# A change to a kernel

A Trainium2 kernel in raw Bass. Each change is traced through the code before it is run; then its result is given, and at the end why.

## The inputs

From the reference program:

~~~python
kernel_name = 'mk_cond_resid_d4_seqx_r4_5d671f'
~~~

The reference program's inputs, by name, type and shape:

~~~text
x: float32 [128, 64, 1024]
cond_128: float32 [128, 128]
fside_S_0: float32 [64]
L0_cond_weight: float32 [64, 16, 9]
L0_cond_c_weight: float32 [64, 128]
L1_cond_W0: float32 [128, 128]
L1_cond_b0: float32 [128]
L1_cond_W1: float32 [128, 128]
L1_cond_b1: float32 [128]
L1_cond_W2: float32 [128, 8]
L1_cond_b2: float32 [8]
L1_cond_weight: float32 [8, 64, 64, 1]
L1_cond_bias_k: float32 [8, 64]
L2_cond_W0: float32 [128, 128]
L2_cond_b0: float32 [128]
L2_cond_W1: float32 [128, 128]
L2_cond_b1: float32 [128]
L2_cond_W2: float32 [128, 8]
L2_cond_b2: float32 [8]
L2_cond_weight: float32 [8, 64, 64, 1]
L2_cond_bias_k: float32 [8, 64]
L3_cond_W0: float32 [128, 128]
L3_cond_b0: float32 [128]
L3_cond_W1: float32 [128, 128]
L3_cond_b1: float32 [128]
L3_cond_W2: float32 [128, 8]
L3_cond_b2: float32 [8]
L3_cond_weight: float32 [8, 64, 64, 1]
L3_cond_bias_k: float32 [8, 64]
~~~

## The kernel

This version passes the check below. Parts that the changes do not touch are left out, as marked.

~~~python
from contextlib import ExitStack
import numpy as np
import concourse.bass as bass
from concourse import mybir
F32 = mybir.dt.float32
F32R = mybir.dt.float32r
ALU = mybir.AluOpType
ACT = mybir.ActivationFunctionType
AX_X = mybir.AxisListType.X
B, C, L = 128, 64, 1024
G, CG = 4, 16
TAPS, PAD = 9, 4
PH = 8
J = L // PH
QP = PH // 2
JX = J + 1
S = 4
NQ = B // S
PR = S // 2
D = 128
K = 8
KR = K + 1
PARTS = 4
NL = 3
N = S * J
NH = C // 2
NG = 4
TG = NH // NG
NTAB = NL * TG
BIAS_TURNS = (5, 13)
BIAS_PRODUCTS = (7, 15)
CONV_AFTER = {3: (1, 0), 6: (1, 1), 9: (1, 2), 12: (1, 3), 16: (2, 0), 20: (2, 1)}
CH = 12
CW = NL * NH * 2 * C // CH
NET = dict(cond=B, w0=NL * D, b01=2 * NL, cw=C, fcol=1, w1=NL * D, w2=NL * K)
KEPT = dict(ident=128, parity=2)
ROW = dict(frow=C, b2=NL * K)
TOEP = dict(toep=2 * G * 128, eye_tap=2 * 128)
def columns(tile, widths):
    out, at = {}, 0
    for name, n in widths.items():
        out[name] = tile[:, at:at + n]
        at += n
    return out
def cond_resid_kernel(nc, x_h, net_h, kept_h, row_h, toep_h, mixrow_h, mats_h, out_h):
    with ExitStack() as ctx:
        def sb(name, shape, dt=F32):
            return ctx.enter_context(nc.sbuf_tensor(name, shape, dt))
        def sem(name):
            return ctx.enter_context(nc.semaphore(name))
        bank = [ctx.enter_context(nc.psum_tensor(f"bank{i}", [128, 512], F32)) for i in range(8)]
        conv_ps, mix_ps = bank[0:4], bank[4:6]
        pair_ps, comp_ps = bank[6], bank[7]
        table = [sb(f"table{n}", [128, B // 2, C]) for n in range(NL)]
        early = columns(table[2][:].rearrange("p b c -> p (b c)"), dict(net=sum(NET.values()), mixrow=NL * K * C))
        net = early["net"]
        mixrow = early["mixrow"][0:C + 1].rearrange("p (n m) -> p n m", n=NL)
        kept = sb("kept", [128, sum(KEPT.values())])
        row = sb("row", [1, sum(ROW.values())])
        part = columns(net, NET)
        cond, cw = part["cond"], part["cw"]
        ident, parity = columns(kept, KEPT).values()
        w0, w1, w2 = (part[n].rearrange("p (n m) -> p n m", n=NL) for n in ("w0", "w1", "w2"))
        b01 = part["b01"].rearrange("p (t n) -> p t n", t=2)
        fcol = part["fcol"][0:C, :]
        frow, b2 = columns(row, ROW).values()
        toep_hi = sb("toep_hi", [128, 2, G, 128], F32R)
        toep_lo = sb("toep_lo", [128, 2, G, 128], F32R)
        mixtab = sb("mixtab", [128, NL, NH, 2 * C], F32R)
        ones = sb("ones", [1, B])
        top = sb("top", [B, NL])
        expo = sb("expo", [B, NL, K])
        total = sb("total", [B, NL])
        recip = sb("recip", [B, NL])
        att = sb("att", [B, NL, K])
# ... lines 76 to 78 left out
        vrow = sb("vrow", [B, C])
        vcol = sb("vcol", [C + 1, B])
# ... lines 81 to 86 left out
        out_sb = sb("out_sb", [128, 2, S, QP * J])
        y_sb, y_hi, y_lo = (mixtab[:, n].rearrange("p (r h s) j -> p r h s j", r=2, h=QP) for n in range(NL))
        y_sb = y_sb.bitcast(F32)
        mats = x_sb[:, 1].rearrange("p g s j -> p (g s j)")[0:KR * CH, 0:CW]
        mats_hi = conv_sb[:, 1].rearrange("p g n -> p (g n)")[0:KR * CH, 0:CW].bitcast(F32R)
        mats_lo = out_sb[:, 0].rearrange("p s n -> p (s n)")[0:KR * CH, 0:CW].bitcast(F32R)
        second = columns(out_sb[:, 1].rearrange("p s n -> p (s n)"), dict(TOEP, hid1=NL * B, hid2=NL * B))
        toep, eye_tap = second["toep"], second["eye_tap"]
        toep_all = out_sb[:, 1].rearrange("p s n -> p (s n)")[:, 0:sum(TOEP.values())]
        hid1, hid2 = (second[n].rearrange("p (n b) -> p n b", n=NL) for n in ("hid1", "hid2"))
        a1_pair = sb("a1_pair", [128, 2, PR, C])
# ... lines 98 to 100 left out
        mix_f = sb("mix_f", [128, S * G, 2, CG])
        mix_hi = sb("mix_hi", [128, 2, S, 128], F32R)
        mix_lo = sb("mix_lo", [128, 2, S, 128], F32R)
        net_in, kept_in, toep_in, mats_in, mixrow_in, tab_in = (
            sem(n) for n in ("net_in", "kept_in", "toep_in", "mats_in", "mixrow_in", "tab_in"))
        mats_hi_set, mats_lo_set, parts_zero, parts_set = (
            sem(n) for n in ("mats_hi_set", "mats_lo_set", "parts_zero", "parts_set"))
        mixtab_zero = sem("mixtab_zero")
        x_in = [sem("x_in0"), sem("x_in1")]
        stored = [sem("stored0"), sem("stored1")]
        ones_set, toep_set, zeros_set = sem("ones_set"), sem("toep_set"), sem("zeros_set")
        hid1_ps, hid1_set, hid2_ps, hid2_set = sem("hid1_ps"), sem("hid1_set"), sem("hid2_ps"), sem("hid2_set")
        c0_ps, c0_set = sem("c0_ps"), sem("c0_set")
        logit_ps, centred, exp_set, att_set = sem("logit_ps"), sem("centred"), sem("exp_set"), sem("att_set")
        softmax_chain, bias_chain = sem("softmax_chain"), sem("bias_chain")
# ... lines 116 to 118 left out
        toep_hi_set, toep_lo_set = sem("toep_hi_set"), sem("toep_lo_set")
# ... lines 120 to 123 left out
        mixf_set, mixhi_set, mixlo_set = sem("mixf_set"), sem("mixhi_set"), sem("mixlo_set")
        mix_done, out_act, out_dve = sem("mix_done"), sem("out_act"), sem("out_dve")
        def shared(t):
            return t % 4 != 3
        def dve_banks(t):
            return sum(shared(u) for u in range(t))
        PEEL = 4
        def wait(eng, s, value):
            if not isinstance(value, int) or value > 0:
                eng.wait_ge(s, value)
        block = ctx.enter_context(nc.Block())
        @block.sync
        def _(sp):
            def load(q, par):
                sp.dma_start(x_sb[:, par].rearrange("p g s j -> p (g s j)"),
                             x_h[bass.ds(q * 128, 128), :]).then_inc(x_in[par], 16)
            def store(q, par):
                sp.wait_ge(out_act, 2 * q + 2)
                sp.wait_ge(out_dve, 2 * q + 2)
                sp.dma_start(out_h[bass.ds(q * 128, 128), :],
                             out_sb[:, par].rearrange("p s n -> p (s n)")).then_inc(stored[par], 16)
            def move(q, par, g):
                if g == 0:
                    wait(sp, ylo_set, q - 1)
                sp.wait_ge(conv_out, 4 * q + g + 1)
                sp.dma_start(y_sb[32 * g:32 * g + 32, par].rearrange("p h s j -> p h (s j)"),
                             conv_sb[:, par, g, :]).then_inc(moved[par], 16)
            sp.dma_start(net, net_h).then_inc(net_in, 16)
            sp.dma_start(kept[:], kept_h).then_inc(kept_in, 16)
            sp.dma_start(row[:], row_h).then_inc(net_in, 16)
            sp.dma_start(toep_all, toep_h).then_inc(toep_in, 16)
            sp.dma_start(mats, mats_h).then_inc(mats_in, 16)
            load(0, 0)
            sp.dma_start(mixrow, mixrow_h).then_inc(mixrow_in, 16)
            sp.wait_ge(mixtab_zero, 2)
            for i, (src, ready) in enumerate(((mats_hi, mats_hi_set), (mats_lo, mats_lo_set))):
                sp.wait_ge(ready, 1)
                for j in range(2):
                    rows = slice(KR * (2 * i + j), KR * (2 * i + j + 1))
                    dst = mixtab[rows].rearrange("k n c m -> k (n c m)").rearrange("k (c n) -> k c n", c=CH)
                    sp.dma_start(dst.bitcast(F32), src.bitcast(F32)).then_inc(tab_in, 16)
            load(1, 1)
            sp.wait_ge(xhi_set, 1)
            sp.wait_ge(xlo_set, 1)
            load(2, 0)
            sp.wait_ge(tab_ps, TG)
            for g in range(G):
                move(0, 0, g)
            def step(q, par):
                if not isinstance(q, int) or q + 2 < NQ:
                    sp.wait_ge(xhi_set, q + 1)
                    sp.wait_ge(xlo_set, q + 1)
                    load(q + 2, par)
                move(q, par, 0)
                if not isinstance(q, int) or q >= 3:
                    store(q - 3, 1 - par)
                for g in range(1, G):
                    move(q, par, g)
            for q in range(1, PEEL):
                step(q, q % 2)
            with sp.Fori(PEEL // 2, NQ // 2 - 1) as it:
                step(2 * it, 0)
                step(2 * it + 1, 1)
            step(NQ - 2, 0)
            step(NQ - 1, 1)
            for q in range(NQ - 3, NQ):
                store(q, q % 2)
            for par in range(2):
                sp.wait_ge(stored[par], 16 * (NQ // 2))
        @block.gpsimd
        def _(pool):
            nc.gpsimd.memset(mixtab[:, 1:].bitcast(F32), 0.0).then_inc(mixtab_zero, 1)
            nc.gpsimd.memset(ones[:], 1.0).then_inc(ones_set, 1)
            nc.gpsimd.memset(vcol[:], 1.0).then_inc(ones_set, 1)
            nc.gpsimd.memset(att_pad[:].bitcast(F32), 0.0).then_inc(parts_zero, 1)
            pool.wait_ge(parts_zero, 1)
            nc.gpsimd.memset(att_parts[:, :, 0::2, K:KR].bitcast(F32), 1.0).then_inc(parts_zero, 1)
            nc.gpsimd.memset(a2_diag[:], 0.0).then_inc(zeros_set, 1)
            nc.gpsimd.memset(a3_diag[:], 0.0).then_inc(zeros_set, 1)
            pool.wait_ge(zeros_set, 2)
            def lower_mats(q, par):
                wait(pool, a21_ps, q - 1)
                wait(pool, a3_in, 2 * q if not isinstance(q, int) or q > 1 else 0)
                here = bass.ds(PR * q, PR)
                wait(pool, pair_in, 3 * q)
                nc.gpsimd.tensor_copy(a1_pair[:, par], table[0][:, here, :]).then_inc(pair_in, 1)
                for h in range(2):
                    rows = slice(C * h, C * h + C)
                    pool.wait_ge(pair_in, 3 * q + h + 1)
                    nc.gpsimd.tensor_copy(a2_diag[rows, par, :, C * h:C * h + C],
                                          table[1][rows, here, :]).then_inc(pair_in, 1)
            def upper_mats(q, par):
                wait(pool, comp_done, q - 1)
                pool.wait_ge(pair_in, 3 * q + 3)
                here = bass.ds(PR * q, PR)
                for h in range(2):
                    rows = slice(C * h, C * h + C)
                    wait(pool, a3_in, 2 * q + h)
                    nc.gpsimd.tensor_copy(a3_diag[rows, par, :, C * h:C * h + C],
                                          table[2][rows, here, :]).then_inc(a3_in, 1)
            def tables_full(t):
                pool.wait_ge(tab_act, t)
                pool.wait_ge(tab_dve, dve_banks(t))
            tables_full(2 * TG)
            lower_mats(0, 0)
            lower_mats(1, 1)
            pool.wait_ge(pair_in, 6)
            tables_full(NTAB)
            upper_mats(0, 0)
            upper_mats(1, 1)
            def step(q, par):
                lower_mats(q, par)
                upper_mats(q, par)
            for q in range(2, PEEL):
                step(q, q % 2)
            with pool.Fori(PEEL // 2, NQ // 2) as it:
                step(2 * it, 0)
                step(2 * it + 1, 1)
        @block.tensor
        def _(pe):
            mm = nc.tensor.matmul
            def conv(q, par, g):
                if g == 0:
                    pe.wait_ge(xhi_set, q + 1)
                    pe.wait_ge(xlo_set, q + 1)
                wait(pe, conv_out, 4 * q + g - 3)
                o = conv_ps[g][:, :].rearrange("p (s j) -> p s j", s=S)
                for i, (w, v) in enumerate(((toep_hi, x_hi), (toep_lo, x_hi), (toep_hi, x_lo))):
                    for d in range(2):
                        last = mm(o, w[:, d, g, :], v[:, par, g, :, d:d + J], start=i + d == 0, stop=i + d == 3)
                last.then_inc(conv_done, 1)
            def compose_lower(q, par):
                pe.wait_ge(pair_in, 3 * q + 3)
                wait(pe, a21_set, 2 * q)
                for pr in range(PR):
                    last = mm(pair_ps[:, C * pr:C * pr + C], a2_diag[:, par, pr, :], a1_pair[:, par, pr, :],
                              start=True, stop=True)
                last.then_inc(a21_ps, 1)
            def compose_upper(q, par):
                pe.wait_ge(a21_set, 2 * q + 2)
                pe.wait_ge(a3_in, 2 * q + 2)
                wait(pe, mixf_set, 2 * q)
                for pr in range(PR):
                    last = mm(comp_ps[:, 128 * pr:128 * pr + 128],
                              a21_dup[:, par, pr].rearrange("p g r i -> p (g r i)"), a3_diag[:, par, pr, :],
                              start=True, stop=True)
                last.then_inc(comp_done, 1)
            def mix(q, par, s):
                if s == 0:
                    pe.wait_ge(yhi_set, q + 1)
                    pe.wait_ge(ylo_set, q + 1)
                    pe.wait_ge(mixlo_set, q + 1)
                wait(pe, out_dve if s % 2 else out_act, 2 * q + s // 2)
                m_hi, m_lo = mix_hi[:, par, s, :], mix_lo[:, par, s, :]
                v_hi, v_lo = y_hi[:, par, :, s, :], y_lo[:, par, :, s, :]
                o = mix_ps[s % 2][:, :].rearrange("p (h j) -> p h j", h=QP)
                mm(o, m_hi, v_hi, start=True, stop=False)
                mm(o, m_lo, v_hi, start=False, stop=False)
                mm(o, m_hi, v_lo, start=False, stop=True).then_inc(mix_done, 1)
            pe.wait_ge(net_in, 32)
            pe.wait_ge(ones_set, 2)
            for n in range(NL):
                last = mm(bank[4][:, B * n:B * n + B], w0[:, n, :], cond, start=True, stop=True)
            last.then_inc(hid1_ps, 1)
            mm(bank[5][:, 0:C], cond, cw, start=True, stop=False)
            mm(bank[5][:, 0:C], ones[:], frow, start=False, stop=True).then_inc(c0_ps, 1)
            mm(bank[6][0:C, 0:B], cw, cond, start=True, stop=True).then_inc(c0_ps, 1)
            pe.wait_ge(hid1_set, NL)
            for n in range(NL):
                last = mm(bank[7][:, B * n:B * n + B], w1[:, n, :], hid1[:, n, :], start=True, stop=True)
            last.then_inc(hid2_ps, 1)
            pe.wait_ge(hid2_set, NL)
            for n in range(NL):
                o = bank[4][:, K * n:K * n + K]
                mm(o, hid2[:, n, :], w2[:, n, :], start=True, stop=False)
                last = mm(o, ones[:], b2[:, K * n:K * n + K], start=False, stop=True)
            last.then_inc(logit_ps, 1)
            pe.wait_ge(toep_hi_set, 1)
            pe.wait_ge(toep_lo_set, 1)
            conv(0, 0, 0)
            conv(0, 0, 1)
            def bias_products(n):
                if n == 0:
                    pe.wait_ge(mixrow_in, 16)
                    pe.wait_ge(c0_set, 2)
                else:
                    pe.wait_ge(vcol_set, n)
                mm(bank[5][:, :], vcol[:], mixrow[:, n, :], start=True, stop=True).then_inc(prod_ps, 1)
            def bias_turn(n):
                pe.wait_ge(vrow_set, n + 1)
                nc.tensor.transpose(bank[5][0:C, 0:B], vrow[:], ident).then_inc(vcol_ps, 1)
            bias_products(0)
            pe.wait_ge(parts_set, 2)
            pe.wait_ge(kept_in, 16)
            for n in range(NL):
                last = nc.tensor.transpose(bank[7][:, B * n:B * n + B], att_pad[:, n, :].bitcast(F32), ident)
            last.then_inc(att_t_ps, 1)
            conv(0, 0, 2)
            conv(0, 0, 3)
            pe.wait_ge(att_t_set, 1)
            pe.wait_ge(tab_in, 16 * PARTS)
            t_bank = [bank[4], bank[6], bank[7]]
            for t in range(NTAB):
# ... lines 327 to 330 left out
                for i in range(NG):
                    last = mm(t_bank[t % 3][:, B * i:B * i + B], mixtab[:, n, NG * c + i, :], att_t[:, n, :],
                              start=True, stop=True)
                last.then_inc(tab_ps, 1)
                if t in CONV_AFTER:
                    q, g = CONV_AFTER[t]
# ... lines 337 to 346 left out
            nc.tensor.transpose(bank[5][:, 0:B], vdup[:].rearrange("b g r o -> b (g r o)"),
                                ident).then_inc(vcol_ps, 1)
            conv(2, 0, 2)
            conv(2, 0, 3)
            pe.wait_ge(tab_act, NTAB)
            pe.wait_ge(tab_dve, dve_banks(NTAB))
            compose_lower(0, 0)
            compose_upper(0, 0)
            compose_lower(1, 1)
            mix(0, 0, 0)
            pe.wait_ge(vcol_set, NL)
            mix(0, 0, 1)
            compose_upper(1, 1)
            mix(0, 0, 2)
            mix(0, 0, 3)
            def step(q, par):
                for g in range(G):
                    conv(q, par, g)
                    if g == 0:
                        compose_lower(q - 1, 1 - par)
                    mix(q - 2, par, g)
                    if g == 1:
                        compose_upper(q - 1, 1 - par)
            step(3, 1)
            with pe.Fori(PEEL // 2, NQ // 2) as it:
                step(2 * it, 0)
                step(2 * it + 1, 1)
# ... lines 374 to 382 left out
        def _(act):
            def x_high(q, it, par):
                act.wait_ge(x_in[par], 16 * it + 16)
                wait(act, conv_done, 4 * q - 4)
                nc.scalar.activation(x_hi[:, par].rearrange("p g s j -> p (g s j)"),
                                     x_sb[:, par].rearrange("p g s j -> p (g s j)"), ACT.Copy).then_inc(xhi_set, 1)
            def conv_copy(q, it, par, g):
                act.wait_ge(conv_done, 4 * q + g + 1)
                if g == 0:
                    wait(act, moved[par], 16 * G * it)
                nc.scalar.activation(conv_sb[:, par, g, :], conv_ps[g][:, :], ACT.Copy).then_inc(conv_out, 1)
            def a21_copy(q, par):
                act.wait_ge(a21_ps, q + 1)
                wait(act, comp_done, q - 1)
                for pr in range(PR):
                    src = pair_ps[:, C * pr:C * pr + C].rearrange("p (g o i) -> p g o i", g=G, o=1)
                    nc.scalar.activation(a21_dup[:, par, pr], src.to_broadcast([128, G, 2, CG]),
                                         ACT.Copy).then_inc(a21_set, 1)
            def mix_high(q, par):
                act.wait_ge(mixf_set, 2 * q + 2)
                nc.scalar.activation(mix_hi[:, par].rearrange("p s n -> p (s n)"),
                                     mix_f[:].rearrange("p a r o -> p (a r o)"), ACT.Copy).then_inc(mixhi_set, 1)
            def finish(q, it, par, s):
                act.wait_ge(mix_done, 4 * q + s + 1)
                if s == 0:
                    wait(act, stored[par], 16 * it)
                nc.scalar.activation(out_sb[:, par, s, :], mix_ps[s % 2][:, :], ACT.Identity,
                                     bias=beta[:, bass.ds(S * q + s, 1)]).then_inc(out_act, 1)
            act.wait_ge(hid1_ps, 1)
            for n in range(NL):
                nc.scalar.activation(hid1[:, n, :], bank[4][:, B * n:B * n + B], ACT.Gelu,
                                     bias=b01[:, 0, n:n + 1]).then_inc(hid1_set, 1)
            act.wait_ge(toep_set, 1)
            nc.scalar.activation(toep_hi[:].rearrange("p d g m -> p (d g m)"), toep,
                                 ACT.Copy).then_inc(toep_hi_set, 1)
            act.wait_ge(hid2_ps, 1)
            for n in range(NL):
                nc.scalar.activation(hid2[:, n, :], bank[7][:, B * n:B * n + B], ACT.Gelu,
                                     bias=b01[:, 1, n:n + 1]).then_inc(hid2_set, 1)
            act.wait_ge(mats_in, 16)
            nc.scalar.activation(mats_hi, mats, ACT.Copy).then_inc(mats_hi_set, 1)
            x_high(0, 0, 0)
            act.wait_ge(centred, 1)
            nc.scalar.activation(expo[:], expo[:], ACT.Exp).then_inc(exp_set, 1)
            conv_copy(0, 0, 0, 0)
            conv_copy(0, 0, 0, 1)
            act.wait_ge(att_t_ps, 1)
            nc.scalar.activation(att_t[:], bank[7][:, 0:NL * B].rearrange("k (n b) -> k n b", n=NL),
                                 ACT.Copy).then_inc(att_t_set, 1)
            conv_copy(0, 0, 0, 2)
            conv_copy(0, 0, 0, 3)
            x_high(1, 0, 1)
            def table_bank(t):
                n, c = divmod(t, TG)
                act.wait_ge(tab_ps, t + 1)
                for half in range(1 if shared(t) else 2):
                    src = t_bank[t % 3][C * half:C * half + C, :].rearrange("m (i p h) -> m p i h", i=NG, h=2)
                    at = NH * half + NG * c
                    for h in range(2):
                        last = nc.scalar.activation(table[n][C * h:C * h + C, :, at:at + NG],
                                                    src[:, :, :, h], ACT.Copy)
                last.then_inc(tab_act, 1)
            t_bank = [bank[4], bank[6], bank[7]]
            for t in range(NTAB):
                table_bank(t)
                if t - 1 in CONV_AFTER:
                    q, g = CONV_AFTER[t - 1]
                    conv_copy(q, q // 2, q % 2, g)
                if t == TG:
                    x_high(2, 1, 0)
                if t - 1 in BIAS_TURNS:
                    act.wait_ge(vcol_ps, BIAS_TURNS.index(t - 1) + 1)
                    nc.scalar.activation(vcol[0:C, :], bank[5][0:C, 0:B], ACT.Copy).then_inc(vcol_set, 1)
            a21_copy(0, 0)
            conv_copy(2, 1, 0, 2)
            conv_copy(2, 1, 0, 3)
            act.wait_ge(vcol_ps, NL)
            nc.scalar.activation(beta[:], bank[5][:, 0:B], ACT.Copy).then_inc(vcol_set, 1)
            x_high(3, 1, 1)
            mix_high(0, 0)
            a21_copy(1, 1)
            act.wait_ge(vcol_set, NL)
            finish(0, 0, 0, 0)
            mix_high(1, 1)
            finish(0, 0, 0, 2)
            def step(q, it, par, it_next):
                if not isinstance(q, int) or q + 1 < NQ:
                    x_high(q + 1, it_next, 1 - par)
                conv_copy(q, it, par, 0)
                a21_copy(q - 1, 1 - par)
                finish(q - 2, it - 1, par, 0)
                conv_copy(q, it, par, 1)
                conv_copy(q, it, par, 2)
                mix_high(q - 1, 1 - par)
                finish(q - 2, it - 1, par, 2)
                conv_copy(q, it, par, 3)
            step(3, 1, 1, 2)
            with act.Fori(PEEL // 2, NQ // 2 - 1) as it:
                step(2 * it, it, 0, it)
                step(2 * it + 1, it, 1, it + 1)
# ... lines 483 to 491 left out
        def _(dve):
            def x_low(q, par):
                dve.wait_ge(xhi_set, q + 1)
                wait(dve, conv_done, 4 * q - 4)
                nc.vector.tensor_tensor(x_lo[:, par].rearrange("p g s j -> p (g s j)"),
                                        x_sb[:, par].rearrange("p g s j -> p (g s j)"),
                                        x_hi[:, par].rearrange("p g s j -> p (g s j)").bitcast(F32),
                                        ALU.subtract).then_inc(xlo_set, 1)
            def y_high(q, it, par):
                dve.wait_ge(moved[par], 16 * G * it + 16 * G)
                wait(dve, mix_done, 4 * q - 4)
                v, hi = (t[:, par].rearrange("p h s j -> p (h s j)") for t in (y_sb, y_hi))
                nc.vector.tensor_copy(hi, v).then_inc(yhi_set, 1)
            def y_low(q, par):
                dve.wait_ge(yhi_set, q + 1)
                v, hi, lo = (t[:, par].rearrange("p h s j -> p (h s j)") for t in (y_sb, y_hi, y_lo))
                nc.vector.tensor_tensor(lo, v, hi.bitcast(F32), ALU.subtract).then_inc(ylo_set, 1)
            def mix_full(q):
                dve.wait_ge(comp_done, q + 1)
                src = comp_ps[:, 0:S * C].rearrange("p (a o) -> p a o", o=CG)
                for r in range(2):
                    nc.vector.tensor_scalar(mix_f[:, :, r, :], src, parity[:, r:r + 1], None,
                                            ALU.mult).then_inc(mixf_set, 1)
            def mix_low(q, par):
                dve.wait_ge(mixhi_set, q + 1)
                nc.vector.tensor_tensor(mix_lo[:, par].rearrange("p s n -> p (s n)"),
                                        mix_f[:].rearrange("p a r o -> p (a r o)"),
                                        mix_hi[:, par].rearrange("p s n -> p (s n)").bitcast(F32),
                                        ALU.subtract).then_inc(mixlo_set, 1)
            def finish(q, it, par, s):
                dve.wait_ge(mix_done, 4 * q + s + 1)
                if s == 1:
                    wait(dve, stored[par], 16 * it)
                nc.vector.tensor_scalar(out_sb[:, par, s, :], mix_ps[s % 2][:, :],
                                        beta[:, bass.ds(S * q + s, 1)], None, ALU.add).then_inc(out_dve, 1)
            def bias_sum(n):
                dve.wait_ge(prod_ps, n + 1)
                if n == 0:
                    dve.wait_ge(att_set, 1)
                for k in range(K):
                    if n + k:
                        dve.wait_ge(bias_chain, n * K + k)
                    ins = nc.vector.scalar_tensor_tensor(
                        out=vrow[:], in0=bank[5][:, C * k:C * k + C], scalar=att[:, n, k:k + 1], in1=vrow[:],
                        op0=ALU.mult, op1=ALU.add).then_inc(bias_chain, 1)
                dve.wait_ge(bias_chain, n * K + K)
                if n < NL - 1:
                    nc.vector.tensor_copy(top[:, 0:1], vrow[:, 0:1]).then_inc(vrow_set, 1)
                else:
                    src = vrow[:].rearrange("b (g o i) -> b g o i", g=G, o=1)
                    nc.vector.tensor_copy(vdup[:], src.to_broadcast([B, G, 2, CG])).then_inc(vrow_set, 1)
            nc.vector.memset(mixtab[:, 0].bitcast(F32), 0.0).then_inc(mixtab_zero, 1)
            dve.wait_ge(toep_in, 16)
            taps = toep.rearrange("p (d g m) -> p d g m", d=2, g=G)
            eyes = eye_tap.rearrange("p (d o m) -> p d o m", d=2, o=1)
            nc.vector.tensor_tensor(taps, taps, eyes.to_broadcast([128, 2, G, 128]), ALU.add).then_inc(toep_set, 1)
            dve.wait_ge(c0_ps, 2)
            nc.vector.tensor_copy(vrow[:], bank[5][:, 0:C]).then_inc(c0_set, 1)
            dve.wait_ge(ones_set, 2)
            nc.vector.tensor_scalar(vcol[0:C, :], bank[6][0:C, 0:B], fcol, None, ALU.add).then_inc(c0_set, 1)
            dve.wait_ge(toep_hi_set, 1)
            nc.vector.tensor_tensor(toep_lo[:].rearrange("p d g m -> p (d g m)"), toep,
                                    toep_hi[:].rearrange("p d g m -> p (d g m)").bitcast(F32),
                                    ALU.subtract).then_inc(toep_lo_set, 1)
            dve.wait_ge(mats_hi_set, 1)
            nc.vector.tensor_tensor(mats_lo, mats, mats_hi.bitcast(F32),
                                    ALU.subtract).then_inc(mats_lo_set, 1)
            x_low(0, 0)
            logits = bank[4][:, 0:NL * K].rearrange("b (n k) -> b n k", n=NL)
            dve.wait_ge(logit_ps, 1)
            nc.vector.tensor_reduce(top[:], logits, AX_X, ALU.max).then_inc(softmax_chain, 1)
            dve.wait_ge(softmax_chain, 1)
            nc.vector.tensor_tensor(expo[:], logits, top[:].unsqueeze(2).to_broadcast([B, NL, K]),
                                    ALU.subtract).then_inc(centred, 1)
            dve.wait_ge(exp_set, 1)
            nc.vector.tensor_reduce(total[:], expo[:], AX_X, ALU.add).then_inc(softmax_chain, 1)
            dve.wait_ge(softmax_chain, 2)
            nc.vector.reciprocal(recip[:], total[:]).then_inc(softmax_chain, 1)
            dve.wait_ge(softmax_chain, 3)
            nc.vector.tensor_tensor(att[:], expo[:], recip[:].unsqueeze(2).to_broadcast([B, NL, K]),
                                    ALU.mult).then_inc(att_set, 1)
            dve.wait_ge(parts_zero, 2)
            dve.wait_ge(att_set, 1)
            twice = att[:].unsqueeze(2).to_broadcast([B, NL, 2, K])
            high = att_parts[:, :, 0::2, 0:K]
            nc.vector.tensor_copy(high, twice).then_inc(parts_set, 1)
            dve.wait_ge(parts_set, 1)
            nc.vector.tensor_tensor(att_parts[:, :, 1::2, 0:K], twice, high.bitcast(F32),
                                    ALU.subtract).then_inc(parts_set, 1)
            bias_sum(0)
            x_low(1, 1)
            def table_bank(t):
                n, c = divmod(t, TG)
                dve.wait_ge(tab_ps, t + 1)
                src = t_bank[t % 3][C:2 * C, :].rearrange("m (i p h) -> m p i h", i=NG, h=2)
                at = NH + NG * c
                for h in range(2):
                    last = nc.vector.tensor_copy(table[n][C * h:C * h + C, :, at:at + NG], src[:, :, :, h])
                last.then_inc(tab_dve, 1)
            t_bank = [bank[4], bank[6], bank[7]]
            for t in range(NTAB):
                if shared(t):
                    table_bank(t)
                if t == TG + 1:
                    x_low(2, 0)
                if t - 1 in BIAS_PRODUCTS:
                    bias_sum(BIAS_PRODUCTS.index(t - 1) + 1)
            y_high(0, 0, 0)
            y_low(0, 0)
            x_low(3, 1)
            mix_full(0)
            mix_low(0, 0)
            dve.wait_ge(vcol_set, NL)
            finish(0, 0, 0, 1)
            y_high(1, 0, 1)
# ... lines 607 to 609 left out
            finish(0, 0, 0, 3)
            def step(q, it, par, it_prev):
                if not isinstance(q, int) or q + 1 < NQ:
                    x_low(q + 1, 1 - par)
                y_high(q - 1, it_prev, 1 - par)
                finish(q - 2, it - 1, par, 1)
                mix_full(q - 1)
                y_low(q - 1, 1 - par)
                mix_low(q - 1, 1 - par)
                finish(q - 2, it - 1, par, 3)
# ... lines 620 to 633 left out
def toeplitz(weight):
    w = weight.reshape(G, CG, CG, TAPS)
    out = np.zeros((CG, PH, 2, G, 2, CG, QP), weight.dtype)
    for p in range(PH):
        for n in range(PH):
            for d in range(2):
                tap = p + PH * d - n
                if 0 <= tap < TAPS:
                    out[:, p, d, :, n % 2, :, n // 2] = w[:, :, :, tap].transpose(2, 0, 1)
    return out.reshape(128, 2, G, 128)
def kernel(**inputs):
# ... lines 645 to 660 left out
    def table_rows(w, m_is_out):
        w = np.concatenate([w, eye[None]])
        w = w if m_is_out else w.transpose(0, 2, 1)
        return w.reshape(KR, C, 2, NH).transpose(0, 3, 2, 1)
    def pack(parts, widths):
        parts = [np.asarray(parts[n]).reshape(-1, w) for n, w in widths.items()]
        rows = max(len(p) for p in parts)
        return np.concatenate([np.pad(p, ((0, rows - len(p)), (0, 0))) for p in parts], 1)
    ws = [a[p + "weight"].reshape(K, C, C) for p in mixes]
    net = {
        "cond": a["cond_128"].T,
        "w0": np.stack([a[p + "W0"] for p in mixes], 1),
        "w1": np.stack([a[p + "W1"] for p in mixes], 1),
        "w2": np.stack([a[p + "W2"] for p in mixes], 1),
        "b01": np.stack([np.stack([a[p + b] for p in mixes], 1) for b in ("b0", "b1")], 1),
# ... lines 676 to 691 left out
    for name, v in arrays.items():
        v = np.ascontiguousarray(v)
        sent[f"in_{name}"] = v
        args.append(nc.dram_tensor(f"in_{name}", v.shape, mybir.dt.from_np(v.dtype), kind="ExternalInput").ap())
    args.append(nc.dram_tensor("out", (NQ * 128, S * QP * J), F32, kind="ExternalOutput").ap())
# ... lines 697 to 700 left out
~~~

## The check

Each version is built for the chip and then run in the instruction-level simulator with its race detector on. The run must end, and the outputs must be finite and agree with the reference within bounds. A version can fail by a data race, a semaphore race, a deadlock, NaN or inf, wrong values, a read of memory that it has not written, or a refusal by the build. The simulator fills memory that was never written with NaN and refuses most reads of bytes that still belong to an earlier tile. The race detector takes semaphore waits and drains, with what follows from them, as order. Queue order serves between TensorE's matmuls and transposes, except in the row-tile case below; on another engine it does not order a compute instruction's write after an earlier compute instruction's read, whatever the distance. It also counts as data races, when nothing orders them, two engines on one PSUM bank and 32-partition quadrant, reads included; two matmuls from different row tiles of one tiling mode into one bank and quadrant; and two Pool instructions in which different Q7 cores both read or both write the same 16 partitions, the cores being counted from each operand's start partition. A wait on an engine's compute instruction covers its earlier compute instructions. Most reads of SBUF or PSUM bytes last written under another tensor's name are refused, padding included.

## Change 1, to the kernel above

~~~diff
--- before.py
+++ after.py
@@ -29,10 +29,12 @@
 NTAB = NL * TG
 BIAS_TURNS = (5, 13)
 BIAS_PRODUCTS = (7, 15)
-CONV_AFTER = {3: (1, 0), 6: (1, 1), 9: (1, 2), 12: (1, 3), 16: (2, 0), 20: (2, 1)}
+CONV_AFTER = {0: (0, 1), 2: (0, 2), 4: (0, 3), 6: (1, 0), 8: (1, 1), 10: (1, 2), 12: (1, 3), 15: (2, 0), 18: (2, 1)}
+SPLIT_AT = {2: 1, 9: 2, 16: 3}
 CH = 12
 CW = NL * NH * 2 * C // CH
 NET = dict(cond=B, w0=NL * D, b01=2 * NL, cw=C, fcol=1, w1=NL * D, w2=NL * K)
+FIRST = NET["cond"] + NET["w0"] + NET["b01"]
 KEPT = dict(ident=128, parity=2)
 ROW = dict(frow=C, b2=NL * K)
 TOEP = dict(toep=2 * G * 128, eye_tap=2 * 128)
@@ -90,6 +92,7 @@
         mats = x_sb[:, 1].rearrange("p g s j -> p (g s j)")[0:KR * CH, 0:CW]
         mats_hi = conv_sb[:, 1].rearrange("p g n -> p (g n)")[0:KR * CH, 0:CW].bitcast(F32R)
         mats_lo = out_sb[:, 0].rearrange("p s n -> p (s n)")[0:KR * CH, 0:CW].bitcast(F32R)
+        vadd = out_sb[:, 0].rearrange("p s n -> p (s n)")[:, CW:CW + C]
         second = columns(out_sb[:, 1].rearrange("p s n -> p (s n)"), dict(TOEP, hid1=NL * B, hid2=NL * B))
         toep, eye_tap = second["toep"], second["eye_tap"]
         toep_all = out_sb[:, 1].rearrange("p s n -> p (s n)")[:, 0:sum(TOEP.values())]
@@ -101,8 +104,8 @@
         mix_f = sb("mix_f", [128, S * G, 2, CG])
         mix_hi = sb("mix_hi", [128, 2, S, 128], F32R)
         mix_lo = sb("mix_lo", [128, 2, S, 128], F32R)
-        net_in, kept_in, toep_in, mats_in, mixrow_in, tab_in = (
-            sem(n) for n in ("net_in", "kept_in", "toep_in", "mats_in", "mixrow_in", "tab_in"))
+        net0_in, net_in, kept_in, toep_in, mats_in, mixrow_in, tab_in = (
+            sem(n) for n in ("net0_in", "net_in", "kept_in", "toep_in", "mats_in", "mixrow_in", "tab_in"))
         mats_hi_set, mats_lo_set, parts_zero, parts_set = (
             sem(n) for n in ("mats_hi_set", "mats_lo_set", "parts_zero", "parts_set"))
         mixtab_zero = sem("mixtab_zero")
@@ -124,7 +127,7 @@
         mixf_set, mixhi_set, mixlo_set = sem("mixf_set"), sem("mixhi_set"), sem("mixlo_set")
         mix_done, out_act, out_dve = sem("mix_done"), sem("out_act"), sem("out_dve")
         def shared(t):
-            return t % 4 != 3
+            return t % 6 != 5
         def dve_banks(t):
             return sum(shared(u) for u in range(t))
         PEEL = 4
@@ -148,12 +151,13 @@
                 sp.wait_ge(conv_out, 4 * q + g + 1)
                 sp.dma_start(y_sb[32 * g:32 * g + 32, par].rearrange("p h s j -> p h (s j)"),
                              conv_sb[:, par, g, :]).then_inc(moved[par], 16)
-            sp.dma_start(net, net_h).then_inc(net_in, 16)
+            sp.dma_start(net[:, 0:FIRST], net_h[:, 0:FIRST]).then_inc(net0_in, 16)
+            sp.dma_start(net[:, FIRST:], net_h[:, FIRST:]).then_inc(net_in, 16)
+            sp.dma_start(row[:], row_h).then_inc(net_in, 16)
+            sp.dma_start(mats, mats_h).then_inc(mats_in, 16)
+            sp.dma_start(toep_all, toep_h).then_inc(toep_in, 16)
+            load(0, 0)
             sp.dma_start(kept[:], kept_h).then_inc(kept_in, 16)
-            sp.dma_start(row[:], row_h).then_inc(net_in, 16)
-            sp.dma_start(toep_all, toep_h).then_inc(toep_in, 16)
-            sp.dma_start(mats, mats_h).then_inc(mats_in, 16)
-            load(0, 0)
             sp.dma_start(mixrow, mixrow_h).then_inc(mixrow_in, 16)
             sp.wait_ge(mixtab_zero, 2)
             for i, (src, ready) in enumerate(((mats_hi, mats_hi_set), (mats_lo, mats_lo_set))):
@@ -192,9 +196,9 @@
                 sp.wait_ge(stored[par], 16 * (NQ // 2))
         @block.gpsimd
         def _(pool):
-            nc.gpsimd.memset(mixtab[:, 1:].bitcast(F32), 0.0).then_inc(mixtab_zero, 1)
             nc.gpsimd.memset(ones[:], 1.0).then_inc(ones_set, 1)
             nc.gpsimd.memset(vcol[:], 1.0).then_inc(ones_set, 1)
+            nc.gpsimd.memset(mixtab[:, 1:].bitcast(F32), 0.0).then_inc(mixtab_zero, 1)
             nc.gpsimd.memset(att_pad[:].bitcast(F32), 0.0).then_inc(parts_zero, 1)
             pool.wait_ge(parts_zero, 1)
             nc.gpsimd.memset(att_parts[:, :, 0::2, K:KR].bitcast(F32), 1.0).then_inc(parts_zero, 1)
@@ -280,28 +284,23 @@
                 mm(o, m_hi, v_hi, start=True, stop=False)
                 mm(o, m_lo, v_hi, start=False, stop=False)
                 mm(o, m_hi, v_lo, start=False, stop=True).then_inc(mix_done, 1)
+            pe.wait_ge(net0_in, 16)
+            for n in range(NL):
+                mm(bank[4][:, B * n:B * n + B], w0[:, n, :], cond, start=True, stop=True).then_inc(hid1_ps, 1)
             pe.wait_ge(net_in, 32)
+            for n in range(NL):
+                pe.wait_ge(hid1_set, n + 1)
+                mm(bank[7][:, B * n:B * n + B], w1[:, n, :], hid1[:, n, :], start=True, stop=True).then_inc(hid2_ps, 1)
             pe.wait_ge(ones_set, 2)
+            logits = bank[4][:, 0:NL * K]
+            mm(logits, ones[:], b2, start=True, stop=False)
             for n in range(NL):
-                last = mm(bank[4][:, B * n:B * n + B], w0[:, n, :], cond, start=True, stop=True)
-            last.then_inc(hid1_ps, 1)
+                pe.wait_ge(hid2_set, n + 1)
+                mm(logits[:, K * n:K * n + K], hid2[:, n, :], w2[:, n, :], start=False,
+                   stop=n == NL - 1).then_inc(logit_ps, 1)
             mm(bank[5][:, 0:C], cond, cw, start=True, stop=False)
             mm(bank[5][:, 0:C], ones[:], frow, start=False, stop=True).then_inc(c0_ps, 1)
             mm(bank[6][0:C, 0:B], cw, cond, start=True, stop=True).then_inc(c0_ps, 1)
-            pe.wait_ge(hid1_set, NL)
-            for n in range(NL):
-                last = mm(bank[7][:, B * n:B * n + B], w1[:, n, :], hid1[:, n, :], start=True, stop=True)
-            last.then_inc(hid2_ps, 1)
-            pe.wait_ge(hid2_set, NL)
-            for n in range(NL):
-                o = bank[4][:, K * n:K * n + K]
-                mm(o, hid2[:, n, :], w2[:, n, :], start=True, stop=False)
-                last = mm(o, ones[:], b2[:, K * n:K * n + K], start=False, stop=True)
-            last.then_inc(logit_ps, 1)
-            pe.wait_ge(toep_hi_set, 1)
-            pe.wait_ge(toep_lo_set, 1)
-            conv(0, 0, 0)
-            conv(0, 0, 1)
             def bias_products(n):
                 if n == 0:
                     pe.wait_ge(mixrow_in, 16)
@@ -312,14 +311,15 @@
             def bias_turn(n):
                 pe.wait_ge(vrow_set, n + 1)
                 nc.tensor.transpose(bank[5][0:C, 0:B], vrow[:], ident).then_inc(vcol_ps, 1)
-            bias_products(0)
             pe.wait_ge(parts_set, 2)
             pe.wait_ge(kept_in, 16)
             for n in range(NL):
                 last = nc.tensor.transpose(bank[7][:, B * n:B * n + B], att_pad[:, n, :].bitcast(F32), ident)
             last.then_inc(att_t_ps, 1)
-            conv(0, 0, 2)
-            conv(0, 0, 3)
+            bias_products(0)
+            pe.wait_ge(toep_hi_set, 1)
+            pe.wait_ge(toep_lo_set, 1)
+            conv(0, 0, 0)
             pe.wait_ge(att_t_set, 1)
             pe.wait_ge(tab_in, 16 * PARTS)
             t_bank = [bank[4], bank[6], bank[7]]
@@ -347,27 +347,29 @@
             nc.tensor.transpose(bank[5][:, 0:B], vdup[:].rearrange("b g r o -> b (g r o)"),
                                 ident).then_inc(vcol_ps, 1)
             conv(2, 0, 2)
-            conv(2, 0, 3)
             pe.wait_ge(tab_act, NTAB)
             pe.wait_ge(tab_dve, dve_banks(NTAB))
             compose_lower(0, 0)
+            conv(2, 0, 3)
             compose_upper(0, 0)
             compose_lower(1, 1)
+            conv(3, 1, 0)
             mix(0, 0, 0)
             pe.wait_ge(vcol_set, NL)
             mix(0, 0, 1)
             compose_upper(1, 1)
             mix(0, 0, 2)
             mix(0, 0, 3)
-            def step(q, par):
+            def step(q, par, done=0):
                 for g in range(G):
-                    conv(q, par, g)
+                    if g >= done:
+                        conv(q, par, g)
                     if g == 0:
                         compose_lower(q - 1, 1 - par)
                     mix(q - 2, par, g)
                     if g == 1:
                         compose_upper(q - 1, 1 - par)
-            step(3, 1)
+            step(3, 1, done=1)
             with pe.Fori(PEEL // 2, NQ // 2) as it:
                 step(2 * it, 0)
                 step(2 * it + 1, 1)
@@ -408,30 +410,26 @@
                     wait(act, stored[par], 16 * it)
                 nc.scalar.activation(out_sb[:, par, s, :], mix_ps[s % 2][:, :], ACT.Identity,
                                      bias=beta[:, bass.ds(S * q + s, 1)]).then_inc(out_act, 1)
-            act.wait_ge(hid1_ps, 1)
             for n in range(NL):
+                act.wait_ge(hid1_ps, n + 1)
+                if n == 0:
+                    act.wait_ge(net0_in, 16)
                 nc.scalar.activation(hid1[:, n, :], bank[4][:, B * n:B * n + B], ACT.Gelu,
                                      bias=b01[:, 0, n:n + 1]).then_inc(hid1_set, 1)
+            for n in range(NL):
+                act.wait_ge(hid2_ps, n + 1)
+                nc.scalar.activation(hid2[:, n, :], bank[7][:, B * n:B * n + B], ACT.Gelu,
+                                     bias=b01[:, 1, n:n + 1]).then_inc(hid2_set, 1)
             act.wait_ge(toep_set, 1)
             nc.scalar.activation(toep_hi[:].rearrange("p d g m -> p (d g m)"), toep,
                                  ACT.Copy).then_inc(toep_hi_set, 1)
-            act.wait_ge(hid2_ps, 1)
-            for n in range(NL):
-                nc.scalar.activation(hid2[:, n, :], bank[7][:, B * n:B * n + B], ACT.Gelu,
-                                     bias=b01[:, 1, n:n + 1]).then_inc(hid2_set, 1)
-            act.wait_ge(mats_in, 16)
-            nc.scalar.activation(mats_hi, mats, ACT.Copy).then_inc(mats_hi_set, 1)
-            x_high(0, 0, 0)
             act.wait_ge(centred, 1)
             nc.scalar.activation(expo[:], expo[:], ACT.Exp).then_inc(exp_set, 1)
-            conv_copy(0, 0, 0, 0)
-            conv_copy(0, 0, 0, 1)
+            x_high(0, 0, 0)
             act.wait_ge(att_t_ps, 1)
             nc.scalar.activation(att_t[:], bank[7][:, 0:NL * B].rearrange("k (n b) -> k n b", n=NL),
                                  ACT.Copy).then_inc(att_t_set, 1)
-            conv_copy(0, 0, 0, 2)
-            conv_copy(0, 0, 0, 3)
-            x_high(1, 0, 1)
+            conv_copy(0, 0, 0, 0)
             def table_bank(t):
                 n, c = divmod(t, TG)
                 act.wait_ge(tab_ps, t + 1)
@@ -448,27 +446,29 @@
                 if t - 1 in CONV_AFTER:
                     q, g = CONV_AFTER[t - 1]
                     conv_copy(q, q // 2, q % 2, g)
-                if t == TG:
-                    x_high(2, 1, 0)
+                if t in SPLIT_AT:
+                    q = SPLIT_AT[t]
+                    x_high(q, q // 2, q % 2)
                 if t - 1 in BIAS_TURNS:
                     act.wait_ge(vcol_ps, BIAS_TURNS.index(t - 1) + 1)
                     nc.scalar.activation(vcol[0:C, :], bank[5][0:C, 0:B], ACT.Copy).then_inc(vcol_set, 1)
+            conv_copy(2, 1, 0, 2)
             a21_copy(0, 0)
-            conv_copy(2, 1, 0, 2)
             conv_copy(2, 1, 0, 3)
             act.wait_ge(vcol_ps, NL)
             nc.scalar.activation(beta[:], bank[5][:, 0:B], ACT.Copy).then_inc(vcol_set, 1)
-            x_high(3, 1, 1)
+            a21_copy(1, 1)
             mix_high(0, 0)
-            a21_copy(1, 1)
+            conv_copy(3, 1, 1, 0)
             act.wait_ge(vcol_set, NL)
             finish(0, 0, 0, 0)
             mix_high(1, 1)
             finish(0, 0, 0, 2)
-            def step(q, it, par, it_next):
+            def step(q, it, par, it_next, done=0):
                 if not isinstance(q, int) or q + 1 < NQ:
                     x_high(q + 1, it_next, 1 - par)
-                conv_copy(q, it, par, 0)
+                if not done:
+                    conv_copy(q, it, par, 0)
                 a21_copy(q - 1, 1 - par)
                 finish(q - 2, it - 1, par, 0)
                 conv_copy(q, it, par, 1)
@@ -476,7 +476,7 @@
                 mix_high(q - 1, 1 - par)
                 finish(q - 2, it - 1, par, 2)
                 conv_copy(q, it, par, 3)
-            step(3, 1, 1, 2)
+            step(3, 1, 1, 2, done=1)
             with act.Fori(PEEL // 2, NQ // 2 - 1) as it:
                 step(2 * it, it, 0, it)
                 step(2 * it + 1, it, 1, it + 1)
@@ -526,43 +526,40 @@
                                         beta[:, bass.ds(S * q + s, 1)], None, ALU.add).then_inc(out_dve, 1)
             def bias_sum(n):
                 dve.wait_ge(prod_ps, n + 1)
-                if n == 0:
-                    dve.wait_ge(att_set, 1)
-                for k in range(K):
-                    if n + k:
-                        dve.wait_ge(bias_chain, n * K + k)
-                    ins = nc.vector.scalar_tensor_tensor(
-                        out=vrow[:], in0=bank[5][:, C * k:C * k + C], scalar=att[:, n, k:k + 1], in1=vrow[:],
-                        op0=ALU.mult, op1=ALU.add).then_inc(bias_chain, 1)
-                dve.wait_ge(bias_chain, n * K + K)
+                terms = mix_f[:].rearrange("b g r i -> b (g r i)").rearrange("b (k c) -> b k c", k=K)
+                nc.vector.tensor_tensor(terms, bank[5][:, :].rearrange("b (k c) -> b k c", k=K),
+                                        att[:, n, :].unsqueeze(2).to_broadcast([B, K, C]),
+                                        ALU.mult).then_inc(bias_chain, 1)
+                dve.wait_ge(bias_chain, 3 * n + 1)
+                nc.vector.tensor_reduce(vadd, terms.rearrange("b k c -> b c k"), AX_X,
+                                        ALU.add).then_inc(bias_chain, 1)
+                dve.wait_ge(bias_chain, 3 * n + 2)
+                nc.vector.tensor_tensor(vrow[:], vrow[:], vadd, ALU.add).then_inc(bias_chain, 1)
+                dve.wait_ge(bias_chain, 3 * n + 3)
                 if n < NL - 1:
                     nc.vector.tensor_copy(top[:, 0:1], vrow[:, 0:1]).then_inc(vrow_set, 1)
                 else:
                     src = vrow[:].rearrange("b (g o i) -> b g o i", g=G, o=1)
                     nc.vector.tensor_copy(vdup[:], src.to_broadcast([B, G, 2, CG])).then_inc(vrow_set, 1)
             nc.vector.memset(mixtab[:, 0].bitcast(F32), 0.0).then_inc(mixtab_zero, 1)
+            dve.wait_ge(mats_in, 16)
+            nc.vector.tensor_copy(mats_hi, mats).then_inc(mats_hi_set, 1)
+            dve.wait_ge(mats_hi_set, 1)
+            nc.vector.tensor_tensor(mats_lo, mats, mats_hi.bitcast(F32), ALU.subtract).then_inc(mats_lo_set, 1)
             dve.wait_ge(toep_in, 16)
             taps = toep.rearrange("p (d g m) -> p d g m", d=2, g=G)
             eyes = eye_tap.rearrange("p (d o m) -> p d o m", d=2, o=1)
             nc.vector.tensor_tensor(taps, taps, eyes.to_broadcast([128, 2, G, 128]), ALU.add).then_inc(toep_set, 1)
-            dve.wait_ge(c0_ps, 2)
-            nc.vector.tensor_copy(vrow[:], bank[5][:, 0:C]).then_inc(c0_set, 1)
-            dve.wait_ge(ones_set, 2)
-            nc.vector.tensor_scalar(vcol[0:C, :], bank[6][0:C, 0:B], fcol, None, ALU.add).then_inc(c0_set, 1)
+            logits = bank[4][:, 0:NL * K].rearrange("b (n k) -> b n k", n=NL)
+            dve.wait_ge(logit_ps, NL)
+            nc.vector.tensor_reduce(top[:], logits, AX_X, ALU.max).then_inc(softmax_chain, 1)
+            dve.wait_ge(softmax_chain, 1)
+            nc.vector.tensor_tensor(expo[:], logits, top[:].unsqueeze(2).to_broadcast([B, NL, K]),
+                                    ALU.subtract).then_inc(centred, 1)
             dve.wait_ge(toep_hi_set, 1)
             nc.vector.tensor_tensor(toep_lo[:].rearrange("p d g m -> p (d g m)"), toep,
                                     toep_hi[:].rearrange("p d g m -> p (d g m)").bitcast(F32),
                                     ALU.subtract).then_inc(toep_lo_set, 1)
-            dve.wait_ge(mats_hi_set, 1)
-            nc.vector.tensor_tensor(mats_lo, mats, mats_hi.bitcast(F32),
-                                    ALU.subtract).then_inc(mats_lo_set, 1)
-            x_low(0, 0)
-            logits = bank[4][:, 0:NL * K].rearrange("b (n k) -> b n k", n=NL)
-            dve.wait_ge(logit_ps, 1)
-            nc.vector.tensor_reduce(top[:], logits, AX_X, ALU.max).then_inc(softmax_chain, 1)
-            dve.wait_ge(softmax_chain, 1)
-            nc.vector.tensor_tensor(expo[:], logits, top[:].unsqueeze(2).to_broadcast([B, NL, K]),
-                                    ALU.subtract).then_inc(centred, 1)
             dve.wait_ge(exp_set, 1)
             nc.vector.tensor_reduce(total[:], expo[:], AX_X, ALU.add).then_inc(softmax_chain, 1)
             dve.wait_ge(softmax_chain, 2)
@@ -578,8 +575,13 @@
             dve.wait_ge(parts_set, 1)
             nc.vector.tensor_tensor(att_parts[:, :, 1::2, 0:K], twice, high.bitcast(F32),
                                     ALU.subtract).then_inc(parts_set, 1)
+            dve.wait_ge(c0_ps, 2)
+            nc.vector.tensor_copy(vrow[:], bank[5][:, 0:C]).then_inc(c0_set, 1)
+            dve.wait_ge(ones_set, 2)
+            nc.vector.tensor_scalar(vcol[0:C, :], bank[6][0:C, 0:B], fcol, None, ALU.add).then_inc(c0_set, 1)
+            x_low(0, 0)
+            dve.wait_ge(c0_set, 2)
             bias_sum(0)
-            x_low(1, 1)
             def table_bank(t):
                 n, c = divmod(t, TG)
                 dve.wait_ge(tab_ps, t + 1)
@@ -592,13 +594,14 @@
             for t in range(NTAB):
                 if shared(t):
                     table_bank(t)
-                if t == TG + 1:
-                    x_low(2, 0)
+                if t - 1 in SPLIT_AT:
+                    q = SPLIT_AT[t - 1]
+                    x_low(q, q % 2)
+                if t == NTAB - 3:
+                    y_high(0, 0, 0)
                 if t - 1 in BIAS_PRODUCTS:
                     bias_sum(BIAS_PRODUCTS.index(t - 1) + 1)
-            y_high(0, 0, 0)
             y_low(0, 0)
-            x_low(3, 1)
             mix_full(0)
             mix_low(0, 0)
             dve.wait_ge(vcol_set, NL)
~~~

### Trace

1. Hunks in order.
- `CONV_AFTER` now starts at `0: (0, 1)`. New `SPLIT_AT = {2: 1, 9: 2, 16: 3}`.
- `FIRST` = 128 + 384 + 6 = 518 columns (cond, w0, b01).
- `vadd`: `out_sb[:, 0]`, columns `CW:CW + C`.
- New semaphore `net0_in`.
- `shared(t)` becomes `t % 6 != 5`.
- SP: the `net` load is split, and the loads are reordered.
- Pool: the `mixtab` memset moves behind `ones` and `vcol`.
- PE prologue: `hid1_ps`, `hid2_ps` and `logit_ps` increment per n. Logits become one group in `bank[4]`. The c0 matmuls (`bank[5]`, `bank[6]`) move later.
- PE: `bias_products(0)` and `conv(0, 0, 0)` follow the `bank[7]` transposes.
- PE tail: `conv(2, 0, 3)` moves, `conv(3, 1, 0)` is hoisted, `step` gets `done`.
- ACT prologue: per-n waits on `hid1_ps` and `hid2_ps`. The `mats_hi` copy leaves. The early `conv_copy` calls for g = 1, 2 and 3 and `x_high(1, 0, 1)` leave.
- ACT table loop and tail: `x_high` by `SPLIT_AT`, `conv_copy(3, 1, 1, 0)` hoisted.
- DVE: `bias_sum` rewritten over `mix_f` and `vadd`. It takes the `mats_hi` copy. The c0 copies and `x_low(0, 0)` move later.
- DVE table loop: `x_low` by `SPLIT_AT`, `y_high(0, 0, 0)` at t = 21.

2. Load split. `net0_in` has one DMA and reaches 16; it covers cond, w0 and b01. PE waits `net0_in` 16 before the w0 matmuls; ACT waits it before its first Gelu. `net_in` still has two DMAs (`net[:, FIRST:]` and `row`), and `pe.wait_ge(net_in, 32)` is their full sum, ahead of w1, w2, cw, b2 and frow. DVE reads `fcol` after `c0_ps` 2, which follows that wait. `kept_in` 16 precedes the first use of `ident`. The loads are ordered.

3. First layer, PE side. The loop is `mm(bank[4][:, B * n:B * n + B], w0[:, n, :], cond, start=True, stop=True).then_inc(hid1_ps, 1)`, with no wait inside.
- n = 0 writes `bank[4]` columns 0:128, `hid1_ps` becomes 1.
- n = 1 writes 128:256, value 2.
- n = 2 writes 256:384, value 3.
All three cover 128 partitions, so all four quadrants.

4. First layer, ACT side. At n = 0 ACT runs `act.wait_ge(hid1_ps, 1)`, then `act.wait_ge(net0_in, 16)`, then the Gelu reads `bank[4][:, 0:128]`. Is that read ordered against PE's writes at n = 1 and n = 2 into the same bank?
- `hid1_ps` ≥ 1 covers only matmul n = 0.
- `net0_in` is a DMA count and says nothing of PE.
- PE's first wait on ACT is `pe.wait_ge(hid1_set, 1)`, which stands after all three matmuls.
So neither direction holds an order between Gelu n = 0 and matmuls n = 1, 2. The columns are disjoint, but the check counts two engines on one bank and quadrant. The Trainium skill, "PSUM — Partial Sum Buffer", states that a different address in the same bank and quadrant still collides, and that guarding goes by bank and quadrant. The earlier code incremented `hid1_ps` once, on `last`, so its wait for 1 covered all three writes. That cover is gone. This is a PSUM bank conflict on `bank[4]`, and the missing order is in the program text, whatever the timing.

5. Second layer. PE n waits `hid1_set` n + 1, writes `bank[7][:, 128n:128n + 128]` and increments `hid2_ps`. ACT issues all three `hid1` Gelus, then waits `hid2_ps` 1 and reads `bank[7][:, 0:128]`. PE n = 1 and n = 2 wait on `hid1_set` 2 and 3, not on `hid2_set`; ACT's wait for 1 covers only n = 0. The same conflict repeats on `bank[7]`, later than step 4.

6. Logits. `mm(logits, ones[:], b2, start=True, stop=False)` writes `bank[4][:, 0:24]` after `hid1_set` 3, so ACT's reads of that bank are complete. It sets the written bits of columns 0:24; the three later matmuls add into 0:8, 8:16 and 16:24 without `start`. DVE waits `logit_ps` 3 before reading, which covers all of them. One question stays: the first matmul contracts over one partition, the others over 128, and the wait between them, `hid2_set`, follows from `hid2_ps`, not from the bias matmul. The check limits its row-tile rule to one tiling mode, and both operands start at partition 0. Any fault here would come after step 4.

7. `bank[5]` and `bank[6]`. c0 matmuls raise `c0_ps` to 2. DVE waits 2, copies to `vrow` and `vcol`, raising `c0_set` to 2. `bias_products(0)` waits `c0_set` 2 before overwriting `bank[5]`. Is there a cycle? DVE reaches the c0 copies after `parts_set` 2; PE issued c0 before `pe.wait_ge(parts_set, 2)`. No wait points backwards here.

8. `mats_hi` on DVE. `dve.wait_ge(mats_in, 16)`, a copy, then `dve.wait_ge(mats_hi_set, 1)` before the subtraction. All operands are SBUF, start at partition 0. `load(1, 1)` overwrites `mats` in `x_sb[:, 1]` after SP's wait on `mats_lo_set` 1, which covers both DVE reads. The removed ACT block took `act.wait_ge(mats_in, 16)` with it; ACT no longer reads `mats`.

9. `bias_sum`. CW = 3·32·2·64/12 = 1024, so `vadd` is columns 1024:1088 of a 2048-column half, clear of `mats_lo` at 0:1024. `terms` is 16·2·16 = 512 = K·C columns of `mix_f`. One tensor input is PSUM, the other SBUF. `bias_chain` runs 1, 2, 3 for n = 0 and 7, 8, 9 for n = 2, matching `3 * n + 1` to `3 * n + 3`. `vadd` is written under `out_sb` before it is read. The removed `dve.wait_ge(att_set, 1)` remains printed before `twice`. `dve.wait_ge(c0_set, 2)` orders the `vrow` read. ACT's `finish(0, 0, 0, 2)` writes columns 1024:1536 after `vcol_set` 3, which follows the last `vrow_set`.

10. Conv order. NTAB = 24. PE order is (0,0), then t = 0, 2, 4 for q = 0, t = 6 to 12 for q = 1, t = 15, 18 for (2,0), (2,1), then (2,2), (2,3), (3,0): `conv_done` counts stay 4q + g + 1. conv(1, 1, 0) at t = 6 needs `xlo_set` 2: ACT splits at t = 2, DVE at t = 3. conv(2, 0, 0) at t = 15 needs 3: ACT t = 9, DVE t = 10, with `conv_done` 4 reached at t = 4. `x_high(3, 1, 1)` at t = 16 needs `x_in[1]` 32 from SP's `step(1, 1)`, which follows the four `move(0, 0, g)`, needing `tab_ps` 8 and `conv_out` 4 (ACT t = 5). These are met. `conv_copy(2, 1, 0, 0)` at t = 16 waits `moved[0]` 64 from the same moves. The waits inside PE's table loop (lines 327 to 330, 337 to 346) are left out, so the effect of the new `shared` on them is not traced. `dve_banks(16)` = 14 and `dve_banks(24)` = 20 derive from `shared` on both sides.

11. Weighing. Step 4 is a two-engine access to `bank[4]` with no semaphore order, among the first instructions of PE and ACT, and absent on every schedule. Step 5 repeats it on `bank[7]`. The operands checked are legal for their engines, and SBUF does not grow. A hang in the later schedule, if one lay in the omitted lines, would be met after these. The forecast is a data race: Gelu n = 0 reading `bank[4]` against matmul n = 1 writing it.

Verdict before the run: it fails with a data race (chance of passing: 4 in 100).

### Result

The version failed with a data race.

~~~text
PsumBankConflict: PSUM bank conflict (core 0): Activation READ(bank4) and the earlier PE WRITE(bank4) both use PSUM bank 4, partitions 0-31, and nothing orders them: the earlier instruction is PE instruction #3 and engine Activation is only synchronized with PE instructions through #1.
Prior Instruction I-426 :  PE Matmult out=[dt.float32@bank4_set+256:[[512, 128], [1, 128]]] in=[dt.float32@table2_set:[[4096, 128], [1, 128]], dt.float32@table2_set+384:[[4096, 128], [1, 128]]] start_tensor_calc=True stop_tensor_calc=True tile_size=(128, 128) tile_position=(0, 0)  update:S[hid1_ps]++1
Current Instruction I-1007 : ACT Activation wait:S[net0_in]>=16 out=[dt.float32@out_sb_set+3328:[[4096, 128], [1, 128]]] in=[dt.float32@bank4_set:[[512, 128], [1, 128]], dt.float32@table2_set+512:[[4096, 128], [1, 1]], 1, 0] func=ActivationFunctionType.Gelu  update:S[hid1_set]++1
~~~

## Trying a fix

Step 4 found this: the Gelu of n = 0, I-1007, reads `bank4` with PE known only through #1, while I-426, PE #3 at +256, is the n = 2 matmul. Step 5 has the same slip on `bank[7]`. Separate banks for each n cure both and keep the per-n waits.

~~~diff
--- before.py
+++ after.py
@@ -287,9 +287,9 @@
             pe.wait_ge(net0_in, 16)
             for n in range(NL):
-                mm(bank[4][:, B * n:B * n + B], w0[:, n, :], cond, start=True, stop=True).then_inc(hid1_ps, 1)
+                mm(bank[n][:, 0:B], w0[:, n, :], cond, start=True, stop=True).then_inc(hid1_ps, 1)
             pe.wait_ge(net_in, 32)
             for n in range(NL):
                 pe.wait_ge(hid1_set, n + 1)
-                mm(bank[7][:, B * n:B * n + B], w1[:, n, :], hid1[:, n, :], start=True, stop=True).then_inc(hid2_ps, 1)
+                mm(bank[5 + n][:, 0:B], w1[:, n, :], hid1[:, n, :], start=True, stop=True).then_inc(hid2_ps, 1)
             pe.wait_ge(ones_set, 2)
             logits = bank[4][:, 0:NL * K]
@@ -415,9 +415,9 @@
                 if n == 0:
                     act.wait_ge(net0_in, 16)
-                nc.scalar.activation(hid1[:, n, :], bank[4][:, B * n:B * n + B], ACT.Gelu,
+                nc.scalar.activation(hid1[:, n, :], bank[n][:, 0:B], ACT.Gelu,
                                      bias=b01[:, 0, n:n + 1]).then_inc(hid1_set, 1)
             for n in range(NL):
                 act.wait_ge(hid2_ps, n + 1)
-                nc.scalar.activation(hid2[:, n, :], bank[7][:, B * n:B * n + B], ACT.Gelu,
+                nc.scalar.activation(hid2[:, n, :], bank[5 + n][:, 0:B], ACT.Gelu,
                                      bias=b01[:, 1, n:n + 1]).then_inc(hid2_set, 1)
             act.wait_ge(toep_set, 1)
~~~

Each Gelu now reads a bank whose only earlier PE write its own count covers. Banks 0 to 2 and 5 to 7 are rewritten by the convolutions, the c0 matmuls and the transposes only after PE has waited for `hid1_set` 3 and `hid2_set` 3. No count or space total changes. The remaining risk is a second fault behind this one: the shared logits group, or the new order against the omitted waits of the table loop. A pass is more likely than not. Chance of passing: 80 in 100.

The patched version passed the check.

The run confirms that a bank for each n removes both conflicts; the patched version was not run on a chip. The patch cures the fault. It adds no wait and keeps the early start of each Gelu. It gives up only some freedom: the c0 matmuls in `bank[5]` and `bank[6]` now have to stay behind the `hid2_set` waits. The `bank[7]` hunks were not tested alone. The printed code shows no further place to mend.

## Why change 1 failed

The rule is in the message and in the Trainium skill, "PSUM — Partial Sum Buffer": two engines on one bank and quadrant collide even at disjoint columns. Before the change, `last.then_inc(hid1_ps, 1)` and `last.then_inc(hid2_ps, 1)` each covered all three writes.

A chip is exposed too: by that skill page, an overlap raises `PSUM_COLLISION` and colliding reads mostly return wrong data, though whether the accesses overlap depends on timing (not run).

The trace in hindsight. Step 4 decided it: it gave the bank, the reader and the uncovered writes. Step 11 forecast matmul n = 1 as the writer; the message names n = 2, which step 4 listed as equally unordered.

Step 5's conflict on `bank[7]` was never reported, as the check stopped earlier and the patched version moves those products to banks 5 to 7. Step 6's open question on the one-partition bias matmul and step 10's untraced waits in the left-out table loop are settled for the simulator only: the patched version keeps those lines and passes.

To carry over. When one increment after a group of matmuls becomes one increment per matmul so that a reader can start early, check which PSUM bank each later matmul writes. Disjoint columns of the same bank and quadrant still need a semaphore order or separate banks.
